# A change to a kernel

A Trainium2 kernel in raw Bass. Each change is traced through the code before it is run; then its result is given, and at the end why.

## The inputs

From the reference program:

~~~python
kernel_name = 'mk_early_fusion_d1_tok_img1024_r4_8d2848'
~~~

The reference program's inputs, by name, type and shape:

~~~text
x: float32 [16, 3, 96, 96]
txt: float32 [16, 128, 256]
L0_tok_W: float32 [768, 256]
L0_tok_b: float32 [256]
L0_tok_cls_token: float32 [1, 1, 256]
L0_attn_W_qkv: float32 [768, 256]
L0_attn_W_o: float32 [256, 256]
L0_ffn_router_w: float32 [256, 8]
L0_ffn_w1: float32 [8, 256, 1024]
L0_ffn_b1: float32 [8, 1024]
L0_ffn_w2: float32 [8, 1024, 256]
L0_ffn_b2: float32 [8, 256]
L0_ffn_gamma: float32 [8, 256]
L0_ffn_beta: float32 [8, 256]
~~~

## The kernel

This version passes the check below. Parts that the changes do not touch are left out, as marked.

~~~python
from collections import namedtuple
from contextlib import ExitStack
import numpy as np
import concourse.bass as bass
from concourse import mybir
F32 = mybir.dt.float32
F16 = mybir.dt.float16
BF16 = mybir.dt.bfloat16
I32 = mybir.dt.int32
U32 = mybir.dt.uint32
ALU = mybir.AluOpType
ACT = mybir.ActivationFunctionType
AX = mybir.AxisListType
P = 128
NB, CH, IMG, PATCH = 16, 3, 96, 16
GRID = IMG // PATCH
NPATCH = GRID * GRID
KP = CH * PATCH * PATCH // P
D = 256
KD = D // P
TXT = 128
S = 1 + NPATCH + TXT
SR = S + 1
TAIL = S - P
HEAD = 1 + NPATCH
NH, DK = 16, 16
PAIRS = NH // 2
E, FF = 8, 1024
KF = FF // P
N = NB * S
TR = 2 * P
REG = N + TR
XROW = D + 2
UNITS = (2 * N + E * (P - 1)) // P
NS = E + 1
NP = (UNITS - E) // 2
TILES = NP + NS
WSCALE = 64.0
VSCALE = 8.0
NEG = -1.0e30
LN1_EPS = 1e-5
MOE_EPS = 1e-6
MSCALE = 16.0
# ... lines 44 to 49 stand in the diff
    if isinstance(value, int):
        eng.wait_ge(sem, value)
        return
    value = eng.to_reg(value)
    eng.wait_ge(stood, 1)
    eng.wait_ge(sem, value)
class Chain:
    def __init__(self, eng, sem, base, stood=None):
        self.eng, self.sem, self.base, self.stood, self.n = eng, sem, base, stood, 0
    def __call__(self, ins, alone=False):
        self.n += 1
        ins.then_inc(self.sem, 1)
        if alone:
            wait_apart(self.eng, self.sem, self.base + self.n, self.stood)
        else:
            self.eng.wait_ge(self.sem, self.base + self.n)
Setup = namedtuple("Setup", "ident pad b1s tc ctot cum took tf ntf gap zf zg ge gp ni table ends")
def setup_views(stage):
    at = [0]
    def take(parts, n, dtype=F32):
        v = stage[0:parts, at[0]:at[0] + n]
        at[0] += n
        return v if dtype == F32 else v.bitcast(dtype)
    te = lambda v: v.rearrange("o (t e) -> o t e", e=E)
    return Setup(ident=take(P, P), b1s=take(P, E * KF), table=take(1, 2 * TILES, I32), pad=take(P, 2 * XROW), tc=take(1, TILES * E + E + TILES), ctot=take(1, E),
                 cum=take(1, 16 * E).rearrange("o (g i e) -> o g i e", g=2, i=4), took=take(1, 6 * E).rearrange("o (i e) -> o i e", i=3),
                 tf=take(1, 3 * TILES).rearrange("o (i t) -> o i t", i=3), ntf=te(take(1, 2 * E)), gap=te(take(1, 2 * E)),
                 zf=take(1, E), zg=take(1, E), ge=te(take(1, TILES * E)), gp=te(take(1, TILES * E)), ni=te(take(1, 3 * E, I32)),
                 ends=take(1, E, I32))
def two_halves(rows):
    return rows.rearrange("(h p) c -> p h c", p=P)
# ... lines 81 to 87 stand in the diff
    row = sp.value_load(table[0:1, bass.ds(t + TILES, 1)], min_val=0, max_val=E * REG)
    sp.dma_start(x_buffers(a)[:, c, 0:nh], two_halves(a["slots"][bass.ds(row, nh * P), :])).then_inc(a["x_in"][c], 16)
def stage_attention(nc, a, wts):
    W1H, W1L, W2H, W2L = wts
    with ExitStack() as ctx:
        sb = lambda n, s, d: ctx.enter_context(nc.sbuf_tensor(n, s, d))
        ps = lambda n, s, d=F32: ctx.enter_context(nc.psum_tensor(n, s, d))
        sem = lambda n: ctx.enter_context(nc.semaphore(n))
        ident = sb("ident", [P, P], F32)
        ident_b = sb("ident_b", [P, P], BF16)
        minus_h = sb("minus_h", [P, P], F16)
        mask_m = sb("mask_m", [P, P], BF16)
        mask_t = sb("mask_t", [P, TAIL], BF16)
        cosT = sb("cosT", [P, S], F32)
        sinT = sb("sinT", [P, S], F32)
        upper = sb("upper", [P, P], BF16)
        ones_b = sb("ones_b", [P, 2], BF16)
        route_c = sb("route_c", [P, 24], F32)
        wq_h = sb("wq_h", [P, KD, 3 * D], F16)
        wq_l = sb("wq_l", [P, KD, 3 * D], F16)
        wo_h = sb("wo_h", [P, KD, D], F16)
        wo_l = sb("wo_l", [P, KD, D], F16)
        rw = sb("rw", [P, KD, E], F32)
        mhalf = sb("mhalf", [P, 2, 1], F32)
        minus = sb("minus", [P, 2, 1], F32)
        H = sb("H", [P, 2, D], F32)
        st1 = sb("st1", [P, 2, 6], F32)
        mv1 = sb("mv1", [P, 2, 2], F32)
        rs1 = sb("rs1", [P, 2, 1], F32)
        nm1 = sb("nm1", [P, 2, 1], F32)
        nb1 = sb("nb1", [P, 2, 1], F32)
        xn = sb("xn", [P, 2, D], F32)
        xh = sb("xh", [P, 2, KD, 2 * P], F16)
        xl = sb("xl", [P, 2, KD, 2 * P], F16)
        rc = sb("rc", [P, 2, 2, S], F32)
        qkhl = sb("qkhl", [P, 8 * S], F16)
        qkh, qkl = [qkhl[:, h * 4 * S:(h + 1) * 4 * S].rearrange("p (a q t) -> p a q t", a=2, q=2) for h in range(2)]
        rsn = qkhl[:, :].bitcast(F32).rearrange("p (a q t) -> p a q t", a=2, q=2)
        VZ = sb("VZ", [P, 2, 2, NH, 2 * DK], F32)
        onesZ = sb("onesZ", [P, 2, 2 * DK], F32)
        QA = sb("QA", [P, 2, PAIRS, SR], F16)
        KA = a["rows"][:, 0:3 * PAIRS * SR // 2].bitcast(F16).rearrange("p (a j t) -> p a j t", a=3, j=PAIRS)
        mx_m = sb("mx_m", [P, 2, PAIRS], F32)
        mx_t = sb("mx_t", [P, 8], F32)
        mT_m = sb("mT_m", [2 * PAIRS, 2, P], F16)
        mT_t = sb("mT_t", [8, 2, P], F16)
        PT = sb("PT", [P, 2, PAIRS, S], F32)
        PTt = sb("PTt", [P, 2, PAIRS, TAIL], F32)
        oT = sb("oT", [P, KD, S], F32)
        ohl = sb("ohl", [P, 2, KD, 2 * P], F16)
        oh, ol = ohl[:, 0], ohl[:, 1]
        x2T = sb("x2T", [P, KD, 2 * P], F32)
        HR = sb("HR", [P, 2, D], F32)
        st2 = sb("st2", [P, 2, 6], F32)
        mv2 = sb("mv2", [P, 2, 2], F32)
        rs2 = sb("rs2", [P, 2, 1], F32)
        nm2 = sb("nm2", [P, 2, 1], F32)
        nb2 = sb("nb2", [P, 2, 1], F32)
        XR = sb("XR", [P, 2, 2, XROW], F32)
        m8 = sb("m8", [P, 2, 8], F32)
        i8 = sb("i8", [P, 2, 8], U32)
        idf = sb("idf", [P, 2, 2], F32)
        df = sb("df", [P, 2, 1], F32)
        ed = sb("ed", [P, 2, 1], F32)
        e1 = sb("e1", [P, 2, 1], F32)
        spare = a["rows"][:, 3 * PAIRS * SR // 2:]
        onehot, prod = [spare[:, i * 4 * E:(i + 1) * 4 * E].rearrange("p (a c e) -> p a c e", a=2, c=2) for i in range(2)]
        cnt = sb("cnt", [P, 2, E], BF16)
        run = sb("run", [P, E], BF16)
        bases = sb("bases", [P, E], BF16)
        slotf = sb("slotf", [P, 2, 2], F32)
        slotu = sb("slotu", [P, 2, 2], U32)
        twin = QA[:, :, :, :].rearrange("p a j t -> p (a j t)").bitcast(F32)
        XR2 = twin[:, 0:4 * XROW].rearrange("p (a c w) -> p a c w", a=2, c=2)
        slotu2 = twin[:, 4 * XROW:4 * XROW + 4].bitcast(U32).rearrange("p (a c) -> p a c", a=2)
        stg = a["stage"][:, :].rearrange("p (a f) -> p a f", a=2)
        v = setup_views(a["stage"])
        cum, took, tf, ntf, gap = v.cum, v.took, v.tf, v.ntf, v.gap
        ctot, zf, zg, ge, gp, ni, tc_, table, ends = v.ctot, v.zf, v.zg, v.ge, v.gp, v.ni, v.tc, v.table, v.ends
        pads = v.pad.rearrange("p (h c) -> p h c", h=2)
# ... lines 168 to 181 left out
        AS = [ps("AS0", [P, 512]), ps("AS1", [P, 512])]
        AT = [ps("AT0", [P, 512]), ps("AT1", [P, 512])]
        LG, RK = (A6[:, w:w + 2 * E].rearrange("p (a e) -> p a e", a=2) for w in (2 * E, 0))
        acc = [bank[:, 0:D] for bank in (A7, AS[0], AS[1], AT[0], AT[1])]
        EARLY = P // NPATCH
        names = ("tokw_in tokb_in emb_mm emb_ok pe_out const_in qwo_in h_in hr_in w1st w2st cleared ready wcv w1hi w2hi w1lo w2lo "
# ... lines 188 to 190 left out
                 "lg_ps df_ok ed_ok cnt_ok rk_ps slot_ok row_ok scattered norm_step route_step place_step norm_step2 scattered2 c_in cleared_tab setup_step ends_ok tab pads").split()
# ... lines 192 to 194 left out
        def await_(eng, name, value):
            if isinstance(value, int) and value <= 0:
                return
            eng.wait_ge(s[name], value)
        def there(b):
            return not isinstance(b, int) or 0 <= b < NB
# ... lines 201 to 203 left out
        def await_scattered(eng, b):
            if b != ASIDE:
                await_(eng, "scattered", 64 * min(b, ASIDE))
        def rows_of(b):
            return H if b == NB - 1 else HR
        def rounds(eng, one):
            for b in range(NB + 4):
                one(b, b % 2)
        CONSTS = [(ident, "ident"), (ident_b, "ident_b"), (minus_h, "minus_h"), (mask_m, "mask_m"), (mask_t, "mask_t"),
                  (cosT, "cosT"), (sinT, "sinT"), (upper, "upper"), (bases, "bases"), (ones_b, "ones_b"), (route_c, "route_c")]
        @block.sync
        def _(sp):
# ... lines 216 to 222 left out
            def load_text(dst, b, landed):
                sp.dma_start(dst[0:1, 0, :], a["cls"].rearrange("a b d -> (a b) d")).then_inc(landed, 16)
                sp.dma_start(dst[HEAD:P, 0, :], txt[bass.ds(b * TXT, P - HEAD), :]).then_inc(landed, 16)
                sp.dma_start(dst[0:TAIL, 1, :], txt[bass.ds(b * TXT + P - HEAD, TAIL), :]).then_inc(landed, 16)
            def load_patches(dst, b, landed):
                if dst is H and b < EARLY:
                    src = emb[b * NPATCH:(b + 1) * NPATCH, 0, :]
                else:
                    src = a["pe_rows"][bass.ds(b * NPATCH, NPATCH), :]
# ... lines 232 to 265 left out
            def store_h2(b):
                sp.wait_ge(s["h2_ok"], b + 1)
                rows = rows_of(b)
                sp.dma_start(a["out"][bass.ds(b * S, P), :], rows[:, 0, :]).then_inc(s["h2_out"], 16)
                sp.dma_start(a["out"][bass.ds(b * S + P, TAIL), :], rows[0:TAIL, 1, :]).then_inc(s["h2_out"], 16)
# ... lines 271 to 275 left out
            def store_first_pad():
                sp.wait_ge(s["c_in"], 16 * 4)
                sp.dma_start(two_halves(a["slots"][E * REG:E * REG + TR, :]), pads).then_inc(s["pads"], 16)
# ... lines 279 to 314 left out
            store_pads(nc, sp, range(E // 2), a, pads, ends, s["pads"])
            sp.wait_ge(s["h2_out"], 32 * NB)
            sp.wait_ge(s["pads"], 16 * (E + 1))
# ... lines 318 to 324 left out
        def _(pool):
# ... lines 326 to 367 left out
            def gates(b):
# ... lines 369 to 375 left out
                nc.gpsimd.tensor_scalar(e1[:, :, :], ed[:, :, :], 1.0, None, ALU.add).then_inc(s["gate_step"], 1)
# ... lines 377 to 379 left out
                nc.gpsimd.tensor_tensor(to[:, :, 0, D:D + 1], e1[:, :, :], minus[:, :, :], ALU.pow).then_inc(s["gate_step"], 1)
                pool.wait_ge(s["gate_step"], 2 * b + 2)
                nc.gpsimd.tensor_tensor(to[:, :, 1, D:D + 1], to[:, :, 0, D:D + 1], ed[:, :, :], ALU.mult).then_inc(s["row_ok"], 1)
            def scatter(b, half):
# ... lines 384 to 390 left out
                for c in range(2):
                    nc.gpsimd.indirect_dma_start(
                        out=a["slots"], out_offset=bass.IndirectOffsetOnAxis(ap=slot[0:n, half, c:c + 1], axis=0),
# ... lines 394 to 396 left out
            first = route_c[:, 18:22].rearrange("p (a b) -> p a b", a=2)
# ... lines 398 to 429 left out
        def _(act):
# ... lines 431 to 436 left out
            nc.scalar.activation(wo_h[:, :, :], wo32, ACT.Copy, scale=WSCALE).then_inc(s["wcv"], 1)
# ... lines 438 to 476 left out
                        nc.scalar.activation(PT[:, odd, a0:a0 + n, :],
                                             AT[odd][:, 0:n * S].rearrange("p (j t) -> p j t", j=n),
                                             ACT.Exp, scale=DK ** -0.5).then_inc(s["exp_ok"], 1)
                    else:
                        nc.scalar.activation(PTt[0:TAIL, odd, :, :],
                                             AT[odd][0:TAIL, 0:PAIRS * TAIL].rearrange("p (j t) -> p j t", j=PAIRS),
                                             ACT.Exp, scale=DK ** -0.5).then_inc(s["exp_ok"], 1)
            def load_w1(b):
                await_(act, "w1lo", b)
                act.dma_start(stg[:, 0, :].rearrange("p (a f) -> p a f", a=1),
                             a["w1"].rearrange("e (k p) f -> p (e k) f", p=P)[:, bass.ds(b, 1), :]).then_inc(s["w1st"], 16)
            def load_w2(b):
                await_(act, "w2lo", b)
                act.dma_start(stg[:, 1, :].rearrange("p (a f) -> p a f", a=4),
                             a["w2"].rearrange("e (k p) f -> p (e k) f", p=P)[:, bass.ds(b * 4, 4), :]).then_inc(s["w2st"], 16)
            def w_high(b, which):
                n, high, landed, done = ((1, W1H, "w1st", "w1hi"), (4, W2H, "w2st", "w2hi"))[which]
                act.wait_ge(s[landed], 16 * b + 16)
                nc.scalar.activation(high[:, bass.ds(b * n, n), :], stg[:, which, :].rearrange("p (a f) -> p a f", a=n),
                                     ACT.Copy, scale=WSCALE).then_inc(s[done], 1)
            def o_high(b):
                act.wait_ge(s["on_ok"], b + 1)
                await_(act, "pj_ps", b)
                nc.scalar.activation(oh[:, :, 0:S], oT[:, :, :], ACT.Copy).then_inc(s["oh_ok"], 1)
            def x2_turned(b):
                act.wait_ge(s["x2t_ps"], b + 1)
                nc.scalar.activation(x2T[:, :, :], A7[:, :].rearrange("p (k t) -> p k t", k=KD), ACT.Copy).then_inc(s["x2t_ok"], 1)
            def x2_copy(b):
                act.wait_ge(s["x2_ok"], b + 1)
                await_scattered(act, b)
                if b == ASIDE:
                    act.wait_ge(s["st_ps"], 8 * NB)
                twice = xn[:, :, :].rearrange("p a (c d) -> p a c d", c=1).to_broadcast([P, 2, 2, D])
                nc.scalar.activation(buffers_of(b)[0][:, :, :, 0:D], twice, ACT.Copy).then_inc(s["x2b_ok"], 1)
            def gate_exp(b):
                act.wait_ge(s["df_ok"], b + 1)
                nc.scalar.activation(ed[:, :, :], df[:, :, :], ACT.Exp).then_inc(s["ed_ok"], 1)
            def one(b, par):
                if there(b - 4):
                    x2_apply(b - 4)
                if there(b - 3):
                    o_high(b - 3)
                if there(b - 2):
                    exps(b - 2, 0)
                if there(b) and there(b - 1):
                    load_w1(b)
                    load_w2(b)
                if there(b - 1):
                    v_copy(b - 1, 1 - par)
                if there(b - 4):
                    x2_turned(b - 4)
                if there(b):
                    highs(b)
                if there(b - 2):
                    exps(b - 2, 1)
                    exps(b - 2, 2)
                if there(b - 4):
                    gate_exp(b - 4)
                    if b == NB + 1:
                        exps(b - 2, 3)
                    x2_copy(b - 4)
                if there(b + 1) and there(b):
                    xn_apply(b + 1)
                if there(b - 2) and b != NB + 1:
                    exps(b - 2, 3)
                if there(b):
                    w_high(b, 0)
                if there(b + 1) and there(b):
                    x_high(b + 1, 1 - par)
                if there(b):
                    w_high(b, 1)
                if there(b + 1) and there(b):
                    x_low(b + 1, 1 - par)
            xn_apply(0)
            x_high(0, 0)
            x_low(0, 0)
            load_w1(0)
            load_w2(0)
            act.wait_ge(s["wcv"], 4)
            rounds(act, one)
# ... lines 557 to 562 stand in the diff
                for t in tiles:
                    n = tok_tiles[t][1]
                    dve.wait_ge(s["emb_mm"], t + 1)
                    nc.vector.tensor_tensor(emb[0:n, t, :], acc[t][0:n, :], pb[0:n, :], ALU.add).then_inc(s["emb_ok"], 1)
            def low_weights():
                dve.wait_ge(s["wcv"], 2)
                nc.vector.scalar_tensor_tensor(out=wq_l[:, :, :], in0=wq32, scalar=WSCALE, in1=wq_h[:, :, :],
                                               op0=ALU.mult, op1=ALU.subtract).then_inc(s["wcv"], 1)
                nc.vector.scalar_tensor_tensor(out=wo_l[:, :, :], in0=wo32, scalar=WSCALE, in1=wo_h[:, :, :],
                                               op0=ALU.mult, op1=ALU.subtract).then_inc(s["wcv"], 1)
            dve.wait_ge(s["tokb_in"], 16)
            dve.wait_ge(s["cleared"], 1)
            embed(range(1))
            def stats(link, src, st, mv, nm, ve):
                for half in range(2):
                    ins = nc.vector.bn_stats(st[:, half, :], src[:, half, :])
                link(ins, alone=True)
                for half in range(2):
                    ins = nc.vector.bn_aggr(mv[:, half, :], st[:, half, :])
                link(ins)
                nc.vector.tensor_scalar(nm[:, :, :], mv[:, :, 0:1], -1.0, None, ALU.mult)
                return nc.vector.tensor_scalar(ve[:, :, :], mv[:, :, 1:2], LN1_EPS, None, ALU.add)
            def norm1_stats(b):
                link = Chain(dve, s["norm_step"], 2 * b, s["cleared"])
                dve.wait_ge(s["h_in"], 64 * b + 64)
                await_(dve, "xn_ok", b)
                stats(link, H, st1, mv1, nm1, rs1).then_inc(s["ve1_ok"], 1)
            def rotate(b):
                dve.wait_ge(s["qk_ps"], b + 1)
                await_(dve, "lo_ok", b)
                for dst, table in ((rc, cosT), (rsn, sinT)):
                    if dst is rsn:
                        await_(dve, "qk_in", 192 * b)
                    nc.vector.tensor_tensor(dst[:, :, :, :], AQ[:, :, 0:2 * S].rearrange("p a (q t) -> p a q t", q=2),
                                            table[:, :].rearrange("p (o q t) -> p o q t", o=1, q=1).to_broadcast([P, 2, 2, S]),
                                            ALU.mult).then_inc(s["rt_ok"], 1)
            def maxima(b, r):
                for odd in range(2):
                    dve.wait_ge(s["s_ps"], 8 * b + 2 * r + odd + 1)
                    if r < 2:
                        nc.vector.tensor_reduce(mx_m[:, odd, 4 * r:4 * r + 4],
                                                AS[odd][:, :].rearrange("p (j t) -> p j t", j=4), AX.X, ALU.max).then_inc(s["s_max"], 1)
                    else:
                        a0, n, gap = TAIL_UNITS[r - 2]
                        nc.vector.tensor_reduce(mx_t[:, odd * 4 + a0:odd * 4 + a0 + n],
                                                AS[odd][:, 0:n * S].rearrange("p (j t) -> p j t", j=n), AX.X, ALU.max).then_inc(s["s_max"], 1)
            def maxima_turned(b, par):
                dve.wait_ge(s["mt_ps"], b + 1)
                nc.vector.scalar_tensor_tensor(out=mT_m[:, par, :], in0=AS[0][0:2 * PAIRS, 0:P], scalar=-1.0 / MSCALE,
                                               in1=mT_m[:, par, :], op0=ALU.mult, op1=ALU.add).then_inc(s["mt_ok"], 1)
                nc.vector.scalar_tensor_tensor(out=mT_t[:, par, :], in0=AS[0][0:8, P:2 * P], scalar=-1.0 / MSCALE,
                                               in1=mT_t[:, par, :], op0=ALU.mult, op1=ALU.add).then_inc(s["mt_ok"], 1)
            def w_low(b, which):
                n, high, low, made, done = ((1, W1H, W1L, "w1hi", "w1lo"), (4, W2H, W2L, "w2hi", "w2lo"))[which]
                dve.wait_ge(s[made], b + 1)
                nc.vector.scalar_tensor_tensor(out=low[:, bass.ds(b * n, n), :], in0=stg[:, which, :].rearrange("p (a f) -> p a f", a=n),
                                               scalar=WSCALE, in1=high[:, bass.ds(b * n, n), :],
                                               op0=ALU.mult, op1=ALU.subtract).then_inc(s[done], 1)
            RS, NS2 = 4, 2
            both = [bank[:, 0:KD * S].rearrange("p (k t) -> p k t", k=KD) for bank in AT]
            def o_sums(b):
                dve.wait_ge(s["sum_ps"], b + 1)
                await_(dve, "oh_ok", b)
                await_(dve, "ol_ok", b)
                nc.vector.reciprocal(oT[:, :, :], both[1]).then_inc(s["rc_ok"], 1)
            def o_norm(b):
                dve.wait_ge(s["pv_ps"], b + 1)
                dve.wait_ge(s["rc_ok"], b + 1)
                nc.vector.tensor_tensor(oT[:, :, :], both[0], oT[:, :, :], ALU.mult).then_inc(s["on_ok"], 1)
            def o_low(b):
                dve.wait_ge(s["oh_ok"], b + 1)
                nc.vector.tensor_tensor(ol[:, :, 0:S], oT[:, :, :], oh[:, :, 0:S], ALU.subtract).then_inc(s["ol_ok"], 1)
            def residual(b, link):
                dve.wait_ge(s["pj_ps"], b + 1)
                rows = rows_of(b)
                if rows is HR:
                    dve.wait_ge(s["hr_in"], 64 * b + 64)
                else:
                    dve.wait_ge(s["xn_ok"], b + 1)
                nc.vector.scalar_tensor_tensor(out=rows[:, :, :], in0=A7[:, :].rearrange("p (a t) -> p a t", a=2),
# ... lines 643 to 645 left out
            def choose(b, link):
# ... lines 647 to 653 left out
                nc.vector.tensor_tensor(df[:, :, :], m8[:, :, 1:2], m8[:, :, 0:1], ALU.subtract).then_inc(s["df_ok"], 1)
                link(nc.vector.tensor_tensor(idf[:, :, :], i8[:, :, 0:2],
                                             route_c[:, 16:18].rearrange("p (a o) -> p a o", o=1).to_broadcast([P, 2, 2]), ALU.add))
                link(nc.vector.tensor_tensor(onehot[:, :, :, :], route_c[:, 0:E].rearrange("p (a c e) -> p a c e", a=1, c=1).to_broadcast([P, 2, 2, E]),
# ... lines 658 to 740 left out
            nc.vector.tensor_scalar(gap[:, 0, :], took[:, 1, 0:E], -float(TR), float(REG), ALU.mult, ALU.add)
            link(nc.vector.tensor_scalar(gap[:, 1, :], took[:, 2, 0:E], -float(P), float(REG), ALU.mult, ALU.add))
            link(nc.vector.tensor_tensor(zg, took[:, 1, 1:E + 1], took[:, 1, 0:E], ALU.subtract))
            link(nc.vector.scalar_tensor_tensor(out=gap[:, 1, :], in0=zg, scalar=float(TR), in1=gap[:, 1, :],
# ... lines 745 to 758 left out
            link(nc.vector.scalar_tensor_tensor(out=tf[:, 1, NP:TILES], in0=took[:, 1, 0:1].to_broadcast([1, NS]), scalar=float(TR),
# ... lines 760 to 768 left out
        def _(pe):
            mm = nc.tensor.matmul
            def embed(tiles):
                for t in tiles:
                    r0, n = tok_tiles[t]
                    for k in range(KP):
                        if t == 0:
                            pe.wait_ge(patch_in[k], 16)
                        ins = mm(acc[t][0:n, :], pt[:, k, r0:r0 + n], pw[:, k, :], start=(k == 0), stop=(k == KP - 1))
# ... lines 778 to 782 left out
            def three(out, xh_, xl_, wh_, wl_, start, stop):
                mm(out, xh_, wh_, start=start, stop=False)
                mm(out, xh_, wl_, start=False, stop=False)
                return mm(out, xl_, wh_, start=False, stop=stop)
            def turn(dst, src, done):
                for k in range(KD):
                    for half in range(2):
                        ins = mm(dst[:, k * 2 * P + half * P:k * 2 * P + half * P + P], src[:, half, k * P:(k + 1) * P], ident[:, :],
                                 start=(k == 0 and half == 0), stop=True, is_transpose=True, skip_group_check=True)
                ins.then_inc(s[done], 1)
# ... lines 793 to 797 left out
            def x_lessen(b, par):
                pe.wait_ge(s["xh_ok"], b + 1)
                for k in range(KD):
                    ins = mm(A6[:, k * 2 * P:(k + 1) * 2 * P], minus_h[:, :], xh[:, par, k, :], start=False, stop=True,
                             skip_group_check=True)
                ins.then_inc(s["xs_ps"], 1)
            def project_qk(b, par):
                pe.wait_ge(s["xl_ok"], b + 1)
                await_(pe, "rt_ok", 2 * b)
                for c in range(4):
                    w = slice(c * P, c * P + P)
                    out = AQ[:, c // 2, (c % 2) * S:(c % 2 + 1) * S]
                    for k in range(KD):
                        mm(out, wq_h[:, k, w], xh[:, par, k, 0:S], start=(k == 0), stop=False)
                        mm(out, wq_h[:, k, w], xl[:, par, k, 0:S], start=False, stop=False)
                        ins = mm(out, wq_l[:, k, w], xh[:, par, k, 0:S], start=False, stop=(k == KD - 1))
# ... lines 814 to 824 left out
            def scores(b, par, r):
# ... lines 826 to 828 left out
                for odd in range(2):
                    wait_bank(b, 2 * r + odd + 1)
                    if r < 2:
                        mm(AS[odd][:, :].rearrange("p (j t) -> p j t", j=4), ident_b[:, :],
                           mask_m[:, :].rearrange("p (j t) -> p j t", j=1).to_broadcast([P, 4, P]), start=True, stop=False,
                           skip_group_check=True)
                    else:
                        n = TAIL_UNITS[r - 2][1]
                        mm(AS[odd][:, 0:n * S].rearrange("p (j t) -> p j t", j=n)[:, :, P:S], ident_b[:, :],
                           mask_t[:, :].rearrange("p (j t) -> p j t", j=1).to_broadcast([P, n, TAIL]),
                           start=True, stop=False, skip_group_check=True)
                if r < 2:
                    for j in range(4):
                        for odd in range(2):
                            rows = slice(64 * odd, 64 * odd + 64)
                            ins = mm(AS[odd][:, j * P:(j + 1) * P], QA[rows, par, 4 * r + j, 0:P], KA[rows, b % 3, 4 * r + j, 0:P],
                                     start=False, stop=(j == 3), skip_group_check=True)
                            if j == 3:
                                ins.then_inc(s["s_ps"], 1)
                else:
                    a0, n, gap = TAIL_UNITS[r - 2]
                    for g in range(2):
                        for j in range(n):
                            jj = a0 + g * gap + j
                            for odd in range(2):
                                rows = slice(64 * odd, 64 * odd + 64)
                                ins = mm(AS[odd][64 * g:64 * g + TAIL, j * S:(j + 1) * S], QA[rows, par, jj, P:S],
                                         KA[rows, b % 3, jj, 0:S], start=False, stop=True, skip_group_check=True)
                                if g == 1 and j == n - 1:
                                    ins.then_inc(s["s_ps"], 1)
            def maxima_turn(b):
                pe.wait_ge(s["s_max"], 8 * b + 8)
                nc.tensor.transpose(AS[0][0:2 * PAIRS, 0:P], mx_m[:, :, :].rearrange("p a j -> p (a j)"), ident[:, :])
                nc.tensor.transpose(AS[0][0:8, P:2 * P], mx_t[:, :], ident[:, :]).then_inc(s["mt_ps"], 1)
            def scores_turned(b, par, r):
# ... lines 864 to 869 left out
                for j in range(n):
                    for odd in range(2):
                        rows = slice(64 * odd, 64 * odd + 64)
                        if r < 3:
                            ins = mm(AT[odd][:, j * S:(j + 1) * S], KA[rows, b % 3, a0 + j, 0:P], QA[rows, par, a0 + j, 0:S],
                                     start=True, stop=True, skip_group_check=True)
                        else:
                            ins = mm(AT[odd][0:TAIL, j * TAIL:(j + 1) * TAIL], KA[rows, b % 3, j, P:S], QA[rows, par, j, P:S],
                                     start=True, stop=True, skip_group_check=True)
                        if j == n - 1:
                            ins.then_inc(s["st_ps"], 1)
            def weighted(b, what, weights):
                for c in range(2):
                    wait_apart(pe, s["sel_ok"], 7 * b + (4, 6)[c], s["cleared"])
                    for odd in range(2):
                        for j in range(4 * c, 4 * c + 4):
                            rows = slice(32 * (j % 4), 32 * (j % 4) + 32)
                            mm(AT[what][rows, c * S:(c + 1) * S], weights(0, j, odd), PT[:, odd, j, :],
                               start=(c == 0 and odd == 0), stop=False, skip_group_check=True)
                wait_apart(pe, s["sel_ok"], 7 * b + 7, s["cleared"])
                for c in range(2):
                    for odd in range(2):
                        for j in range(4 * c, 4 * c + 4):
                            rows = slice(32 * (j % 4), 32 * (j % 4) + 32)
                            ins = mm(AT[what][rows, c * S + P:(c + 1) * S], weights(1, j, odd), PTt[:, odd, j, :],
                                     start=False, stop=(c == 1 and odd == 1), skip_group_check=True)
# ... lines 896 to 902 left out
            def project(b):
                pe.wait_ge(s["ol_ok"], b + 1)
                await_(pe, "x2t_ok", b)
                for half in range(2):
                    for k in range(KD):
                        t = slice(half * P, half * P + P)
                        ins = three(A7[:, half * D:(half + 1) * D], oh[:, k, t], ol[:, k, t], wo_h[:, k, :], wo_l[:, k, :],
                                    k == 0, k == KD - 1)
                ins.then_inc(s["pj_ps"], 1)
            def x2_turn(b):
                pe.wait_ge(s["x2_ok"], b + 1)
                turn(A7, xn, "x2t_ps")
            def logits(b):
                pe.wait_ge(s["x2t_ok"], b + 1)
                pe.wait_ge(s["v_ok"], 2 * min(b + 4, NB))
                await_(pe, "slot_ok", b)
                for half in range(2):
                    for k in range(KD):
                        ins = mm(LG[:, half, :], x2T[:, k, half * P:(half + 1) * P], rw[:, k, :],
                                 start=(k == 0), stop=(k == KD - 1))
                ins.then_inc(s["lg_ps"], 1)
            def ranks(b):
                pe.wait_ge(s["cnt_ok"], b + 1)
                await_(pe, "slot_ok", b)
                if b == NB - 1:
                    for i, part in enumerate((run[:, :], cnt[:, 0, :], cnt[:, 1, :])):
                        mm(AQ[:, 0, 0:E], ones_b[:, 0:1].to_broadcast([P, P]), part, start=(i == 0), stop=(i == 2))
                for half in range(2):
                    out = RK[:, half, :]
                    mm(out, upper[:, :], cnt[:, half, :], start=True, stop=False)
                    ones = ones_b[:, 0:1].to_broadcast([P, P])
                    mm(out, ones, bases[:, :], start=False, stop=False)
                    if half:
                        mm(out, ones, cnt[:, 0, :], start=False, stop=False)
                    ins = mm(out, ones, run[:, :], start=False, stop=True)
                ins.then_inc(s["rk_ps"], 1)
            x_turn(0)
            x_lessen(0, 0)
            pe.wait_ge(s["wcv"], 4)
            def one(b, par):
                if there(b):
                    project_qk(b, par)
                if b == 0:
                    embed(range(3, len(tok_tiles)))
                    pe.wait_ge(s["rows_in"], 48)
                if there(b - 1):
                    scores(b - 1, 1 - par, 0)
                if there(b - 2):
                    scores_turned(b - 2, par, 0)
                if there(b - 1):
                    project_v(b - 1, 1 - par, b + 1 if there(b) else b)
                if there(b - 4):
                    x2_turn(b - 4)
                if there(b - 1):
                    scores(b - 1, 1 - par, 1)
                if there(b - 2):
                    scores_turned(b - 2, par, 1)
                if there(b - 4):
                    logits(b - 4)
                if there(b - 1):
                    scores(b - 1, 1 - par, 2)
                if there(b - 2):
                    scores_turned(b - 2, par, 2)
                if b == NB + 1:
                    scores_turned(b - 2, par, 3)
                if there(b - 3):
                    project(b - 3)
                if there(b - 4):
                    ranks(b - 4)
                if there(b - 1):
                    scores(b - 1, 1 - par, 3)
                if there(b - 2) and b != NB + 1:
                    scores_turned(b - 2, par, 3)
                if there(b - 1):
                    maxima_turn(b - 1)
                if there(b + 1) and there(b):
                    x_turn(b + 1)
                if there(b - 2):
                    sums(b - 2)
                if there(b + 1) and there(b):
                    x_lessen(b + 1, 1 - par)
# ... lines 984 to 989 stand in the diff
    with ExitStack() as ctx:
        sb = lambda n, s, d: ctx.enter_context(nc.sbuf_tensor(n, s, d))
        sem = lambda n: ctx.enter_context(nc.semaphore(n))
        v = setup_views(a["stage"])
        ident, b1s, table = v.ident, v.b1s, v.table
        gam = sb("gam", [P, E, D], F32)
        bet = sb("bet", [P, E, D], F32)
        b2s = sb("b2s", [P, E, D], F32)
        X = x_buffers(a)
        gd = sb("gd", [P, RING, 2, 2], F32)
        xh = sb("xh2", [P, 2, KD, TR], F16)
        xl = sb("xl2", [P, 2, KD, TR], F16)
        hf = sb("hf", [P, KF, TR], F32)
        hh = sb("hh", [P, 2, KF, TR], F16)
        hl = sb("hl", [P, 2, KF, TR], F16)
        xb = sb("xb", [P, 2, 2, D], F32)
        r = a["stage"][:, FF:FF + 2 * D].rearrange("p (a d) -> p a d", a=2)
        st = sb("st", [P, 2, 6], F32)
        mv = sb("mv", [P, 2, 2], F32)
        rs = sb("rs", [P, 2, 1], F32)
        rg = sb("rg", [P, 2, 1], F32)
        ve = sb("ve", [P, 2, 1], F32)
        mhalf = sb("mhalf2", [P, 2, 1], F32)
        nrm = sb("nrm", [P, 2, D], F32)
        y = sb("y", [P, 2, 2, D], F32)
        du = sb("du", [P, 2, 2, 1], U32)
        XT = [ctx.enter_context(nc.psum_tensor(f"XT{i}", [P, KD, TR], F32)) for i in range(2)]
        HP = [ctx.enter_context(nc.psum_tensor(f"HP{i}", [P, FB, TR], F32)) for i in range(KF // FB)]
        OP = [ctx.enter_context(nc.psum_tensor(f"OP{i}", [P, 2, D], F32)) for i in range(2)]
        names = ("ve_ok rs_ok half_ok params_in ready2 xt_ps xh_ok xl_ok gd_ok h_ps h_ok hh_ok hl_ok o_ps xb_ok r_ok "
                 "norm_step2 nrm_ok scaled_ok y_ok y_out").split()
        s = {n: sem(n) for n in names}
        x_in = a["x_in"]
        block = ctx.enter_context(nc.Block())
        def rounds(eng, one):
            for t in range(RING):
                one(t, t)
            fours = (NP - 1) // RING
            with eng.Fori(1, fours) as g:
                for c in range(RING):
                    one(g * RING + c, c)
            for t in range(fours * RING, TILES + 3):
                one(t, t % RING)
        def there(t):
            return not isinstance(t, int) or 0 <= t < TILES
        def halves(t):
            return 2 if not isinstance(t, int) or t < NP else 1
        def stored(t):
            return 32 * t if not isinstance(t, int) or t <= NP else 16 * (t + NP)
        def await_(eng, sem_, value):
            if isinstance(value, int) and value <= 0:
                return
            eng.wait_ge(sem_, value)
        def expert_of(eng, t):
            return eng.value_load(table[0:1, bass.ds(t, 1)], min_val=0, max_val=E - 1)
        def x_arrived(eng, t, c):
            eng.wait_ge(x_in[c], 16 * (t // RING + 1) if isinstance(t, int) else (t + (RING - c)) * (16 // RING))
        @block.sync
        def _(sp):
            def load_params():
                for dst, n in ((b2s, "b2"), (gam, "gamma"), (bet, "beta")):
                    sp.dma_start(dst[:, :, :].rearrange("p e d -> p (e d)"),
                                 a[n].rearrange("(o e) d -> o (e d)", o=1).to_broadcast([P, E * D])).then_inc(s["params_in"], 16)
            def load(t, c):
                free = t - (RING - 1)
                if not isinstance(t, int):
                    free = sp.to_reg(free)
                await_(sp, s["xt_ps"], free)
                await_(sp, s["gd_ok"], free)
                await_(sp, s["xb_ok"], free)
                load_tile(sp, a, table, t, c, halves(t))
# ... lines 1061 to 1067 stand in the diff
        def _(pe):
            mm = nc.tensor.matmul
            def turn(t, c):
                x_arrived(pe, t, c)
                await_(pe, s["xl_ok"], t - 1)
                for k in range(KD):
                    for half in range(halves(t)):
                        ins = nc.tensor.transpose(XT[c % 2][:, k, half * P:(half + 1) * P], X[:, c, half, k * P:(k + 1) * P], ident[:, :])
                ins.then_inc(s["xt_ps"], 1)
            def up(t, c, e):
                par, n = c % 2, halves(t) * P
                pe.wait_ge(s["xl_ok"], t + 1)
                for bank in range(KF // FB):
                    await_(pe, s["h_ok"], (t - 1) * (KF // FB) + bank + 1)
                    for f in range(FB):
                        for k in range(KD):
                            off = k * FF + (bank * FB + f) * P
                            wh = W1H[:, :, :].rearrange("p a f -> p (a f)")[:, bass.ds(e * (KD * FF) + off, P)]
                            wl = W1L[:, :, :].rearrange("p a f -> p (a f)")[:, bass.ds(e * (KD * FF) + off, P)]
                            out = HP[bank][:, f, 0:n]
                            mm(out, wh, xh[:, par, k, 0:n], start=(k == 0), stop=False)
                            mm(out, wh, xl[:, par, k, 0:n], start=False, stop=False)
                            ins = mm(out, wl, xh[:, par, k, 0:n], start=False, stop=(k == KD - 1))
                    ins.then_inc(s["h_ps"], 1)
            def down(t, c, e):
                par = c % 2
                await_(pe, s["r_ok"], t - 1)
                for half in range(halves(t)):
                    rows = slice(half * P, (half + 1) * P)
                    for f in range(KF):
                        if half == 0 and f % FB == 0:
                            pe.wait_ge(s["hl_ok"], (KF // FB) * t + f // FB + 1)
                        wh = W2H[:, :, :].rearrange("p a f -> p (a f)")[:, bass.ds(e * (KF * D) + f * D, D)]
                        wl = W2L[:, :, :].rearrange("p a f -> p (a f)")[:, bass.ds(e * (KF * D) + f * D, D)]
                        mm(OP[par][:, half, :], hh[:, par, f, rows], wh, start=(f == 0), stop=False)
                        mm(OP[par][:, half, :], hh[:, par, f, rows], wl, start=False, stop=False)
                        ins = mm(OP[par][:, half, :], hl[:, par, f, rows], wh, start=False, stop=(f == KF - 1))
                ins.then_inc(s["o_ps"], 1)
            turn(0, 0)
            expert = {}
            def one(t, c):
                before = (c - 1) % RING
                if there(t - 1) and (before not in expert or c == 0):
                    expert[before] = expert_of(pe, t - 1)
                if there(t):
                    expert[c] = expert_of(pe, t)
                if there(t) and there(t + 1):
                    turn(t + 1, (c + 1) % RING)
                if there(t):
                    up(t, c, expert[c])
                if there(t - 1):
                    down(t - 1, before, expert[before])
            rounds(pe, one)
        @block.scalar
        def _(act):
            def x_high(t, c):
                act.wait_ge(s["xt_ps"], t + 1)
                await_(act, s["h_ps"], (KF // FB) * (t - 1))
                n = halves(t) * P
                nc.scalar.activation(xh[:, c % 2, :, 0:n], XT[c % 2][:, :, 0:n], ACT.Copy).then_inc(s["xh_ok"], 1)
            def gelu(t, c, bank, e):
                n, w = (KF // FB) * t + bank + 1, halves(t) * P
                act.wait_ge(s["h_ps"], n)
                await_(act, s["hl_ok"], n - KF // FB)
                for f in range(FB):
                    ins = nc.scalar.activation(hf[:, bank * FB + f, 0:w], HP[bank][:, f, 0:w], ACT.Gelu,
                                               bias=b1s[:, bass.ds(e * KF + (bank * FB + f), 1)], scale=1.0 / WSCALE)
                ins.then_inc(s["h_ok"], 1)
            def gelu_high(t, c, bank):
                if bank == 0:
                    await_(act, s["o_ps"], t - 1)
                act.wait_ge(s["h_ok"], (KF // FB) * t + bank + 1)
                f = slice(FB * bank, FB * bank + FB)
                w = halves(t) * P
                nc.scalar.activation(hh[:, c % 2, f, 0:w], hf[:, f, 0:w], ACT.Copy).then_inc(s["hh_ok"], 1)
            x_high(0, 0)
            def one(t, c):
                if there(t) and there(t + 1):
                    x_high(t + 1, (c + 1) % RING)
                if there(t):
# ... lines 1148 to 1153 left out
        def _(dve):
# ... lines 1155 to 1195 left out
            def shifted(t, c):
                e = expert_of(dve, t)
                dve.wait_ge(s["scaled_ok"], t + 1)
                for half in range(halves(t)):
                    ins = nc.vector.scalar_tensor_tensor(out=y[:, c % 2, half, :],
                                                         in0=bet[:, :, :].rearrange("p e d -> p (e d)")[:, bass.ds(e * D, D)],
# ... lines 1202 to 1205 left out
            def one(t, c):
                link = Chain(dve, s["norm_step2"], (t - 2) * CH, s["ready2"])
                c2 = (c - 2) % RING
                if isinstance(t, int) and t == 2:
# ... lines 1210 to 1224 left out
        def _(pool):
# ... lines 1226 to 1228 left out
            def of_expert(table_, e, nh):
                row = table_[:, :, :].rearrange("p e d -> p (e d)")[:, bass.ds(e * D, D)]
# ... lines 1231 to 1241 left out
            def scatter(t, c):
                if not isinstance(t, int) or t:
                    wait_apart(pool, s["y_out"], stored(t), s["half_ok"])
                wait_apart(pool, s["y_ok"], t + 1, s["half_ok"])
                for half in range(halves(t)):
                    nc.gpsimd.indirect_dma_start(
                        out=a["out"], out_offset=bass.IndirectOffsetOnAxis(ap=du[:, c % 2, half, :], axis=0),
# ... lines 1249 to 1265 left out
def build(nc, a):
    with ExitStack() as ctx:
        a["rows"] = ctx.enter_context(nc.sbuf_tensor("rows", [P, RING * 2 * XROW], F32))
# ... lines 1269 to 1276 left out
def constants():
# ... lines 1278 to 1308 left out
    c["route_c"] = r
# ... lines 1310 to 1314 left out
    which = np.concatenate([np.arange(NP), np.arange(NS)])
    t[0, :TILES * E] = np.repeat(which, E)
    t[0, TILES * E:TILES * E + E] = np.arange(E) * REG
    t[0, TILES * E + E:] = which * np.repeat([TR, P], [NP, NS])
# ... lines 1319 to 1324 left out
def kernel(**inputs):
# ... lines 1326 to 1343 left out
    a["out"] = nc.dram_tensor("out_0", (N + TR, D), _mybir.dt.float32, kind="ExternalOutput").ap()
    a["pe_rows"] = nc.dram_tensor("pe_rows", (NB * NPATCH, D), _mybir.dt.float32).ap()
    a["slots"] = nc.dram_tensor("slots", (E * REG + TR, XROW), _mybir.dt.float32).ap()
# ... lines 1347 to 1349 left out
~~~

## The check

Each version is built for the chip and then run in the instruction-level simulator with its race detector on. The run must end, and the outputs must be finite and agree with the reference within bounds. A version can fail by a data race, a semaphore race, a deadlock, NaN or inf, wrong values, a read of memory that it has not written, or a refusal by the build. The simulator fills memory that was never written with NaN and refuses most reads of bytes that still belong to an earlier tile. The race detector takes semaphore waits and drains, with what follows from them, as order. Queue order serves between TensorE's matmuls and transposes, except in the row-tile case below; on another engine it does not order a compute instruction's write after an earlier compute instruction's read, whatever the distance. It also counts as data races, when nothing orders them, two engines on one PSUM bank and 32-partition quadrant, reads included; two matmuls from different row tiles of one tiling mode into one bank and quadrant; and two Pool instructions in which different Q7 cores both read or both write the same 16 partitions, the cores being counted from each operand's start partition. A wait on an engine's compute instruction covers its earlier compute instructions. Most reads of SBUF or PSUM bytes last written under another tensor's name are refused, padding included.

## Change 1, to the kernel above

~~~diff
--- before.py
+++ after.py
@@ -44,6 +44,7 @@
 TAIL_UNITS = [(0, 3, 4), (3, 1, 4)]
 RING = 4
 EARLY_TILES = 2
+FILL = 80
 ST_UNITS = [(0, 3), (3, 3), (6, 2)]
 SLOT = 64
 def wait_apart(eng, sem, value, stood):
@@ -81,7 +82,7 @@
 def store_pads(nc, eng, experts, a, pads, ends, done):
     for e in experts:
         z = eng.value_load(ends[0:1, e:e + 1], min_val=0, max_val=E * REG - TR)
-        eng.dma_start(two_halves(a["slots"][bass.ds(z, TR), :]), pads).then_inc(done, 16)
+        eng.dma_start(a["slots"][bass.ds(z, P), :], pads[:, 0, :]).then_inc(done, 16)
 def x_buffers(a):
     return a["rows"][:, :].rearrange("p (c h w) -> p c h w", c=RING, h=2)
 def load_tile(sp, a, table, t, c, nh):
@@ -557,6 +558,7 @@
             act.wait_ge(s["c_in"], 16 * 4)
             act.wait_ge(s["ends_ok"], 1)
             store_pads(nc, act, range(E // 2, E), a, pads, ends, s["pads"])
+            nc.scalar.activation(e1[:, :, :], ed[:, :, :], ACT.Gelu)
         @block.vector
         def _(dve):
             def embed(tiles):
@@ -984,6 +986,8 @@
                 if there(b - 2):
                     values(b - 2, par)
             rounds(pe, one)
+            for i in range(FILL):
+                mm(AS[i % 2][:, 0:2 * P], oh[:, 0, 0:P], wo_h[:, 0, :], start=True, stop=True, skip_group_check=True)
 FB = 2
 def stage_experts(nc, a, wts):
     W1H, W1L, W2H, W2L = wts
@@ -1061,7 +1065,7 @@
             def one(t, c):
                 if there(t) and not (isinstance(t, int) and t < EARLY_TILES):
                     load(t, c)
-                if isinstance(t, int) and t == 1:
+                if isinstance(t, int) and t == 2:
                     load_params()
             rounds(sp, one)
         @block.tensor
~~~

### Trace

1. The diff by hunk.
   - `FILL = 80` is a new constant.
   - `store_pads` writes P rows from `pads[:, 0, :]` at `z`, where it wrote TR rows. `done` still gets 16.
   - ACT gains `activation(e1, ed, ACT.Gelu)` after its `store_pads`, with no increment.
   - PE gains 80 matmuls into `AS[0]`/`AS[1]` columns 0:256, reading `oh` and `wo_h`.
   - SP issues `load_params` at t == 2, not t == 1.

2. Pads: can a tile read a slot row past `z + 127`? S = 165 and N = 2640, so UNITS = (5280 + 1016)//128 = 49, NP = 20, NS = 9. Twenty pairs and nine singles hold 49 units. That budget fits only if a pair takes two whole units of ceil(count/128): at worst 49 - 40 = 9 singles, and otherwise at most 8 odd units. Rounding pairs up would need more singles than 9.
   - The line `gap[:, 0, :] = took*(-TR) + REG` steps from one expert's last pair to the next region.
   - The `zg` term with `scalar=float(TR)` starts the singles right behind the pairs.
   - For a count of 700, units = 6, so three pairs cover 768 rows and 68 pad rows are read. An overshoot stays at or below 127. The lines that form `took` are left out, but the sizes point to this.

3. Idle tiles reach `max_val=E * REG`. `store_first_pad` still writes TR rows there through `two_halves`, so an idle pair tile's 256 rows are filled. For `z`, the first 128 rows get the same bytes as before, since `(h p)` puts half 0 first. Both sides are [128, 514] and the outer size 128 is kept. The final wait, `16 * (E + 1)` = 144, still counts 8 + 1 DMAs. No fault is seen here.

4. `load_params` at t == 2: `rounds` runs `for t in range(RING)` with integers 0 to 3, so it is issued once. Before it, `load(2, 2)` has free = -1, and `await_` returns without waiting. SP therefore reaches the parameters with no wait on a consumer, and no cycle forms. This closes at `if isinstance(value, int) and value <= 0: return`.

5. PE fill: i = 0 writes AS[0], i = 1 AS[1], and i = 79 AS[1]. The output is 256 fp32 = 1 KiB in one bank, and both operands are F16 on 128 partitions. Is a DVE read of AS still open? The last are `maxima(15, ...)` and `maxima_turned(15)`. PE later passes `pe.wait_ge(s["x2_ok"], b + 1)` and `pe.wait_ge(s["cnt_ok"], b + 1)` with b = 15, which follow DVE's later work and cover those reads.
   - `oh` was last written by `o_high(15)`. `project(15)` waited for `ol_ok` 16, behind which DVE waited for `oh_ok` 16.
   - `wo_h` is covered by `wcv` 4. Every matmul has start=True on full rows, and nothing reads the result. Between these full-row matmuls and TensorE's earlier matmuls and transposes queue order serves. Closed.

6. ACT Gelu, operand legality: `e1` and `ed` are [128, 2, 1] F32 in SBUF, which ScalarE may read and write. The Trainium skill's ScalarE page lists Gelu in a set apart from exp, so this looks like an early table load. The value is unused, but its destination is a live tensor.

7. Who touches `e1`? Pool in `gates(15)` writes it: `tensor_scalar(e1, ed, 1.0, None, ALU.add)`. It then reads it: `tensor_tensor(to[:, :, 0, D:D + 1], e1, minus, ALU.pow)`, with an increment of `gate_step`. Is the new ACT write ordered after these? ACT's last round is b = 19: `x2_apply(15)`, `x2_turned(15)`, `gate_exp(15)`, `x2_copy(15)`. Its printed waits are then `x2t_ps`, `df_ok`, `x2_ok`, `scattered`, `c_in` 64 and `ends_ok` 1. None names `gate_step`, `row_ok` or `scattered` for batch 15. `await_scattered` caps at `64 * min(b, ASIDE)` and is skipped at ASIDE.

8. Could `ends_ok` carry Pool's work? `ends` belongs to the setup tables. The printed chain of that setup is DVE work on `took`, `gap` and `tf`, fed by the counts that PE puts in AQ after `cnt_ok`. `cnt_ok` descends from the route choice (`df`, `idf`, `onehot`), not from the gates. The gates feed only the row columns and `row_ok`, on the way to the scatter. A hidden DVE wait, such as one on `cleared_tab`, might come behind Pool's last gates. Those lines are left out, and no printed line gives that edge.

9. The input raises a second question. `ed` is written by `gate_exp(15)` on the same ACT queue, and only `x2_copy(15)` and the pad DMAs stand between. The Trainium skill's VectorE page says a same-engine read after a write needs a semaphore and names a stale ScalarE case. ACT does not wait for `ed_ok` itself. Only a route back through Pool would cover it, and none is printed.

10. Weighing: the pads, parameters and fill matmuls close. The Gelu write to `e1` has no shown order against Pool's write and read for batch 15, and its `ed` read shares that lack. The forecast is a data race on `e1` or `ed` at the end of the attention stage. The doubt is a hidden Pool-to-DVE edge before `ends_ok`.

Verdict before the run: it fails with a data race (chance of passing: 38 in 100).

### Result

The version failed with a data race.

~~~text
RaceCondition: Single-core race (core 0)
READ(ed) without proper synchronization with prior op WRITE(ed) which is Activation instruction #405, but this READ is only synchronized with Activation instructions through #404.
Prior Instruction I-2469 : ACT Activation wait:S[df_ok]>=16 out=[dt.float32@ed_set:[[2, 128], [1, 2]]] in=[dt.float32@df_set:[[2, 128], [1, 2]], 0, 1, 0] func=ActivationFunctionType.Exp  update:S[ed_ok]++1
Current Instruction I-2531 : ACT Activation out=[dt.float32@e1_set:[[2, 128], [1, 2]]] in=[dt.float32@ed_set:[[2, 128], [1, 2]], 0, 1, 0] func=ActivationFunctionType.Gelu 
~~~

## Trying a fix

Step 9 found the reported half: I-2531, the Gelu, reads `ed` without covering I-2469, Activation #405, the Exp of `gate_exp(15)`. The repair waits for `ed_ok` 16. Step 7's unordered write of `e1` is mended too, by `gate_step` 32, which Pool's last `ALU.pow` completes.

~~~diff
--- before.py
+++ after.py
@@ -559,4 +559,6 @@
             act.wait_ge(s["ends_ok"], 1)
             store_pads(nc, act, range(E // 2, E), a, pads, ends, s["pads"])
+            act.wait_ge(s["ed_ok"], NB)
+            act.wait_ge(s["gate_step"], 2 * NB)
             nc.scalar.activation(e1[:, :, :], ed[:, :, :], ACT.Gelu)
         @block.vector
~~~

Sixteen `gate_exp` calls bring `ed_ok` to 16, and `gates` adds two to `gate_step` per batch, so 32 marks Pool's last read of `e1`. Pool's last gates need nothing that ACT issues after these waits, so no cycle should form. What remains is whether the unconsumed Gelu and fill matmuls are ordered before the next stage reuses their memory; the block's end likely does that. Chance of passing: 84 in 100.

The patched version passed the check.

The run confirms that the two waits remove the reported race and cause no deadlock; the patched version was not run on a chip. They cure the fault and keep the Gelu. The `gate_step` wait was not tested alone; it gives up the overlap of the Gelu with Pool's last gates. That those gates need nothing ACT issues later rested partly on left-out lines. A wait for `row_ok` at 16 would likely serve instead (not run).

## Why change 1 failed

On ScalarE, VectorE and Pool a same-engine read after a write needs order beyond the queue: the message applies this to two ACT instructions, and the Trainium skill's VectorE page names a ScalarE case.

Before the change no printed ACT instruction read `ed` after `gate_exp` or wrote `e1`. Pool used both, so as far as the printed lines show `ed_ok` and `gate_step` had only to serve Pool.

On a chip a stale `ed` would only spoil a discarded Gelu value, and an instruction stands between the two. The write to `e1` is worse: if it landed between the add and the `ALU.pow` of Pool's `gates(15)`, the routing gates of batch 15 would be wrong. How likely that is stays open (not run).

The trace in hindsight. The forecast was right, and step 9 decided it.

Step 3 is false in "Both sides are [128, 514]": XROW = 256 + 2 = 258, so each side is [128, 258]. Its conclusion stands.

The result settles the doubt of step 8, if Pool's gates wait for `ed_ok` (left out): an edge from the finished gates to `ends_ok` would then have covered the read of `ed`. So the `e1` race of step 7 is likely real too. The message does not name it, and the patched version orders it by `gate_step`.

Step 2 inferred how `took` is formed and step 8 guessed at hidden DVE waits, both on left-out lines.

To carry over. When an instruction is added at the end of a ScalarE, VectorE or Pool queue, find each operand's last writer and, for an operand it writes, its last readers, and check that a wait or drain before the new instruction covers them, even when they are on the same engine.
